# Zero-padded per-head K stacks so that the score matmuls contract over all 128 partitions

A Trainium2 kernel in raw Bass, reviewed for correctness before it was run.

## The reference

~~~python
import numpy as np
import jax
import jax.numpy as jnp
def _softmax(x, axis=-1):
    return jax.nn.softmax(x, axis=axis)
def _gelu(x):
    return jax.nn.gelu(x, approximate=True)
def _silu(x):
    return jax.nn.silu(x)
def _sigmoid(x):
    return jax.nn.sigmoid(x)
def _layernorm(x, axis=-1, eps=1e-05):
    m = jnp.mean(x, axis=axis, keepdims=True)
    v = jnp.var(x, axis=axis, keepdims=True)
    return (x - m) / jnp.sqrt(v + eps)
def _scatter_add(tgt, idx, src, axis=0):
    return tgt.at[idx].add(src)
def _segment_sum(src, seg, n):
    return jax.ops.segment_sum(src, seg, n)
kernel_name = 'mk_macaron_d1_jaxref_r8_cf6bf5'
def setup_inputs(seed: int=0):
    np.random.seed(seed)
    _w = jnp.asarray
    def _L0_attn_setup():
        import jax, jax.numpy as jnp
        import numpy as np
        import math
        EMBED_DIM = 256
        NUM_HEADS = 16
        HEAD_DIM = EMBED_DIM // NUM_HEADS
        ROPE_BASE = 10000.0
        def apply_rope(x):
            B, S, H, D = x.shape
            half = D // 2
            positions = jnp.arange(S, dtype=x.dtype)
            inv_freq = 1.0 / ROPE_BASE ** (jnp.arange(0, D, 2, dtype=x.dtype) / D)
            angles = positions[:, None] * inv_freq[None, :]
            sin = jnp.sin(angles)[None, :, None, :]
            cos = jnp.cos(angles)[None, :, None, :]
            x1, x2 = (x[..., :half], x[..., half:])
            return jnp.concatenate([x1 * cos - x2 * sin, x1 * sin + x2 * cos], axis=-1)
        key = jax.random.key(seed)
        ks = jax.random.split(key, 5)
        B, S, E = (2, 256, EMBED_DIM)
        scale = 1.0 / math.sqrt(E)
        return {'x': jax.random.normal(ks[0], (B, S, E), dtype=jnp.float32), 'wq': jax.random.normal(ks[1], (E, E), dtype=jnp.float32) * scale, 'wk': jax.random.normal(ks[2], (E, E), dtype=jnp.float32) * scale, 'wv': jax.random.normal(ks[3], (E, E), dtype=jnp.float32) * scale, 'wo': jax.random.normal(ks[4], (E, E), dtype=jnp.float32) * scale}
    _L0_attn_in = _L0_attn_setup()
    def _L0_ffn_setup():
        import jax, jax.numpy as jnp
        import numpy as np
        D_MODEL = 256
        D_EXPERT = 1024
        EPS = 1e-08
        def ternary_quant(w):
            scale = jnp.mean(jnp.abs(w)) + EPS
            q = jnp.clip(jnp.round(w / scale), -1.0, 1.0) * scale
            return w + jax.lax.stop_gradient(q - w)
        key = jax.random.key(seed)
        k_x, k_up, k_gate, k_down = jax.random.split(key, 4)
        std_in = 1.0 / np.sqrt(D_MODEL)
        std_exp = 1.0 / np.sqrt(D_EXPERT)
        return {'x': jax.random.normal(k_x, (4, 256, D_MODEL), dtype=jnp.float32), 'W_up': jax.random.normal(k_up, (D_EXPERT, D_MODEL), dtype=jnp.float32) * std_in, 'W_gate': jax.random.normal(k_gate, (D_EXPERT, D_MODEL), dtype=jnp.float32) * std_in, 'W_down': jax.random.normal(k_down, (D_MODEL, D_EXPERT), dtype=jnp.float32) * std_exp}
    _L0_ffn_in = _L0_ffn_setup()
    _d = {'L0_attn_x': _L0_attn_in['x'], 'L0_attn_wq': _L0_attn_in['wq'], 'L0_attn_wk': _L0_attn_in['wk'], 'L0_attn_wv': _L0_attn_in['wv'], 'L0_attn_wo': _L0_attn_in['wo'], 'L0_ffn_W_up': _L0_ffn_in['W_up'], 'L0_ffn_W_gate': _L0_ffn_in['W_gate'], 'L0_ffn_W_down': _L0_ffn_in['W_down']}
    _x0 = _d['L0_attn_x']
    _d['L0_attn_x'] = jax.random.normal(jax.random.fold_in(jax.random.key(seed), 1), (16, 256, 256), dtype=_x0.dtype)
    del _x0
    return _d
def reference(L0_attn_x, L0_attn_wq, L0_attn_wk, L0_attn_wv, L0_attn_wo, L0_ffn_W_up, L0_ffn_W_gate, L0_ffn_W_down):
    def _L0_attn_ref(x, wq, wk, wv, wo):
        import jax, jax.numpy as jnp
        import numpy as np
        import math
        EMBED_DIM = 256
        NUM_HEADS = 16
        HEAD_DIM = EMBED_DIM // NUM_HEADS
        ROPE_BASE = 10000.0
        def apply_rope(x):
            B, S, H, D = x.shape
            half = D // 2
            positions = jnp.arange(S, dtype=x.dtype)
            inv_freq = 1.0 / ROPE_BASE ** (jnp.arange(0, D, 2, dtype=x.dtype) / D)
            angles = positions[:, None] * inv_freq[None, :]
            sin = jnp.sin(angles)[None, :, None, :]
            cos = jnp.cos(angles)[None, :, None, :]
            x1, x2 = (x[..., :half], x[..., half:])
            return jnp.concatenate([x1 * cos - x2 * sin, x1 * sin + x2 * cos], axis=-1)
        B, S, E = x.shape
        H, D = (NUM_HEADS, HEAD_DIM)
        q = (x @ wq).reshape(B, S, H, D)
        k = (x @ wk).reshape(B, S, H, D)
        v = (x @ wv).reshape(B, S, H, D)
        q = apply_rope(q)
        k = apply_rope(k)
        scores = jnp.einsum('bqhd,bkhd->bhqk', q, k) / math.sqrt(D)
        causal = jnp.triu(jnp.full((S, S), -jnp.inf, dtype=x.dtype), k=1)
        scores = scores + causal[None, None, :, :]
        attn = jax.nn.softmax(scores, axis=-1)
        out = jnp.einsum('bhqk,bkhd->bqhd', attn, v).reshape(B, S, E)
        return out @ wo
    def _L0_ffn_ref(x, W_up, W_gate, W_down):
        import jax, jax.numpy as jnp
        import numpy as np
        D_MODEL = 256
        D_EXPERT = 1024
        EPS = 1e-08
        def ternary_quant(w):
            scale = jnp.mean(jnp.abs(w)) + EPS
            q = jnp.clip(jnp.round(w / scale), -1.0, 1.0) * scale
            return w + jax.lax.stop_gradient(q - w)
        wu = ternary_quant(W_up)
        wg = ternary_quant(W_gate)
        wd = ternary_quant(W_down)
        up = jnp.einsum('bsd,ed->bse', x, wu)
        gate = jnp.einsum('bsd,ed->bse', x, wg)
        hidden = jax.nn.silu(up) * gate
        return jnp.einsum('bse,de->bsd', hidden, wd)
    x = L0_attn_x
    x = x + 0.5 * _L0_ffn_ref(_layernorm(x, axis=-1), L0_ffn_W_up, L0_ffn_W_gate, L0_ffn_W_down)
    x = x + _L0_attn_ref(_layernorm(x, axis=-1), L0_attn_wq, L0_attn_wk, L0_attn_wv, L0_attn_wo)
    x = x + 0.5 * _L0_ffn_ref(_layernorm(x, axis=-1), L0_ffn_W_up, L0_ffn_W_gate, L0_ffn_W_down)
    return x
_drawn_inputs = setup_inputs
def setup_inputs(seed=0):
    import zlib
    import numpy as np
    out = dict(_drawn_inputs(seed))
    spreads = {}
    factors = {}
    for name, (base, spread) in spreads.items():
        noise = np.random.default_rng([zlib.crc32(name.encode()), seed]).standard_normal(out[name].shape)
        drawn = base * np.exp(spread * noise) if base else spread * noise
        out[name] = jnp.asarray(drawn.astype(out[name].dtype))
    for name, factor in factors.items():
        out[name] = (out[name] * factor).astype(out[name].dtype)
    return out
~~~

## The kernel before

This version passed the check below.

Parts that the change does not touch are left out, as marked.

~~~python
from contextlib import ExitStack
import numpy as np
import concourse.bass as bass
from concourse import mybir
ALU = mybir.AluOpType
ACT = mybir.ActivationFunctionType
AX = mybir.AxisListType
F32 = mybir.dt.float32
F16 = mybir.dt.float16
BF16 = mybir.dt.bfloat16
I32 = mybir.dt.int32
RMAX = bass.bass_isa.ReduceOp.max
RADD = bass.bass_isa.ReduceOp.add
P = 128
NBATCH = 16
SEQ = 256
E = 256
HID = 1024
HEADS = 16
HD = E // HEADS
NT = SEQ // P
NC = E // P
W = NT * E
CHUNKS = HID // P
ROUNDS = CHUNKS // 2
SLOTS = HEADS // 2
STK = 4 * HD
VW = 2 * HD + 1
X_SCALE = 2.0 ** 11
W_SCALE = 2.0 ** 14
Q_SCALE = 2.0 ** 6
QKV_OUT = Q_SCALE / (X_SCALE * W_SCALE)
LN_EPS = 1e-5
QUANT_EPS = 1e-8
MASKED = -1.5 * 2.0 ** 127
MISC = [
# ... lines 37 to 40 left out
STACK_DVE = ("stack_k0", "stack_q0", "stack_q1")
PE_SLOT = ["scores", "product_v", "misc_a", "transpose_0", "up", "gate", "transpose_1", "misc_b",
           "down"]
PE_OTHER = {
# ... lines 45 to 48 left out
ACT_SLOT = ["misc_a", "prob_hi_0", "tanh", "exps_0", "prob_hi_1", "exps_1", "misc_b", "hidden_hi"]
ACT_OTHER = {
# ... lines 51 to 57 left out
ACT_EXTRA = {
    (3, "hidden_hi"): "rope_hi_0", (4, "hidden_hi"): "rope_hi_1",
}
DVE_SLOT = ["row_max", "pv_inverse", "exp_biases", "pv_add", "misc_a", "pv_scale", "silu", "hidden",
            "prob_lo_1", "misc_b"]
DVE_OTHER = {
# ... lines 64 to 68 left out
DVE_EXTRA = {
# ... lines 70 to 76 left out
POOL_SLOT = [
# ... lines 78 to 86 left out
FIRST_STEP = -1
LOOP_FROM, LOOP_TO = 4, 14
LAST_STEP = NBATCH + 3
# ... lines 90 to 102 left out
class Step:
    def __init__(self, first, i=None):
        self.first, self.i = first, i
        self.parity = first % 2
    def live(self, lag):
        return live(self.first - lag)
    def at(self, count, least=1):
        a = count(self.first)
        if self.i is None:
            return max(a, 0)
        slope = count(self.first + 2) - a
        assert count(self.first + 4) - a == 2 * slope and a >= least
        return self.i * slope + a
def run_steps(engine, body, before={}):
    for t in range(FIRST_STEP, LOOP_FROM):
        if t in before:
            before[t]()
        body(Step(t))
    with engine.Fori(0, (LOOP_TO - LOOP_FROM) // 2) as i:
        body(Step(LOOP_FROM, i))
        body(Step(LOOP_FROM + 1, i))
    for t in range(LOOP_TO, LAST_STEP + 1):
        body(Step(t))
def macaron_kernel(nc, x, wqkvo, w_up_t, w_gate_t, w_down_t, ident, mask, rope_cos, rope_sin, out):
    with ExitStack() as ctx:
        def sb(name, shape, dt=F32):
            return ctx.enter_context(nc.sbuf_tensor(name, shape, dt))
        def ps(name, shape, dt=F32):
            return ctx.enter_context(nc.psum_tensor(name, shape, dt))
        def sem(name):
            return ctx.enter_context(nc.semaphore(name))
        ident_f = sb("ident_f", [P, P])
        ident_h = sb("ident_h", [P, P], F16)
        ident_b = sb("ident_b", [P, P], BF16)
        mask_f = sb("mask_f", [P, 2 * P])
# ... lines 138 to 143 left out
        raw_w = sb("raw_w", [P, NC, 4, E])
        tern_up = sb("tern_up", [P, NC, HID], F16)
        tern_gate = sb("tern_gate", [P, NC, HID], F16)
        tern_down = sb("tern_down", [P, CHUNKS, E], F16)
        below = sb("below", [P, NC * HID], F16)
        w_hi = sb("w_hi", [P, NC, 4, E], F16)
        w_lo = sb("w_lo", [P, NC, 4, E], F16)
        w_absmax = sb("w_absmax", [P, NC * 4])
        w_max = sb("w_max", [P, 4])
# ... lines 153 to 156 left out
        abs_sum = sb("abs_sum", [P, 4])
        abs_sum_all = sb("abs_sum_all", [P, 4])
        tern_scale = sb("tern_scale", [P, 4])
        thr_hi = sb("thr_hi", [P, 4])
        thr_lo = sb("thr_lo", [P, 4])
        scale_prod = sb("scale_prod", [P, 4])
        tanh_scale = sb("tanh_scale", [P, 1])
        down_scale = sb("down_scale", [P, 1])
        exp_scale = sb("exp_scale", [P, 1])
        neg_exp_scale = sb("neg_exp_scale", [P, 1])
        proj_scale = sb("proj_scale", [P, 1])
        minus_half = sb("minus_half", [P, NT])
        xs = sb("xs", [P, NBATCH * W])
        stats = {k: sb(f"stats{k}", [P, NT, 6]) for k in (1, 2, 3)}
        mv = {k: sb(f"mv{k}", [P, NT, 2]) for k in (1, 2, 3)}
        var_s = {k: sb(f"var_s{k}", [P, NT]) for k in (1, 2, 3)}
        rstd = {k: sb(f"rstd{k}", [P, NT]) for k in (1, 2, 3)}
        centred = {k: sb(f"centred{k}", [P, NT, E]) for k in (1, 2)}
        xhat = {k: sb(f"xhat{k}", [P, NT, E]) for k in (1, 2, 3)}
        xt_hi = {k: sb(f"xt_hi{k}", [P, NC, SEQ], F16) for k in (1, 2, 3)}
        xt_lo = {k: sb(f"xt_lo{k}", [P, NC, SEQ], F16) for k in (1, 2, 3)}
        tanh_b = sb("tanh_b", [P, 512])
        silu_b = sb("silu_b", [P, 512])
        hid = sb("hid", [P, 2, 512])
        hid_h = sb("hid_h", [P, 2, 2, SEQ], F16)
        hid_l = sb("hid_l", [P, 2, 2, SEQ], F16)
        qk_rows = sb("qk_rows", [P, NT, 2 * E])
        rope_c = sb("rope_c", [P, NT, 2 * E])
        rope_s = sb("rope_s", [P, NT, 2 * E])
        rope_r = sb("rope_r", [P, NT, 2 * E])
        q_row = sb("q_row", [P, NT, HEADS, 4, HD], F16)
        k_row = sb("k_row", [P, NT, HEADS, 4, HD], F16)
        q_stk = sb("q_stk", [P, 2, SLOTS, SEQ], F16)
        k_stk = sb("k_stk", [P, 2, SLOTS, SEQ], F16)
        v_row = sb("v_row", [P, 2, NT * HEADS, VW], F16)
        neg_max = sb("neg_max", [P, 4])
        exp_bias = sb("exp_bias", [P, 4])
        prob = sb("prob", [P, 2, 2, 384])
        prob_t = sb("prob_t", [P, 2, 384])
        prob_h = sb("prob_h", [P, 2, 2, 384], F16)
        prob_l = sb("prob_l", [P, 2, 2, 384], F16)
        inv_sum = sb("inv_sum", [P, NT, 2, 1])
        pv_sum = sb("pv_sum", [P, NT, 2, HD])
        attn = sb("attn", [P, NT, E])
        attn_h = sb("attn_h", [P, NC, SEQ], F16)
        attn_l = sb("attn_l", [P, NC, SEQ], F16)
        up_ps = ps("up_ps", [P, 512])
        gate_ps = ps("gate_ps", [P, 512])
        down_ps = ps("down_ps", [P, 512])
        score_ps = ps("score_ps", [P, 2, 512])
        probt_ps = ps("probt_ps", [P, 512])
        pv_ps = ps("pv_ps", [P, 512])
        misc_ps = ps("misc_ps", [P, 512])
        misc_h16 = misc_ps[:, :].bitcast(F16)
        x_loaded = [sem("x_even_loaded"), sem("x_odd_loaded")]
        up_loaded, gate_loaded, down_loaded = sem("up_loaded"), sem("gate_loaded"), sem("down_loaded")
        w_loaded, ident_loaded, mask_loaded = sem("w_loaded"), sem("ident_loaded"), sem("mask_loaded")
        rope_loaded, out_stored = sem("rope_loaded"), sem("out_stored")
        abs_done, abs_all, tern_done = sem("abs_done"), sem("abs_all"), sem("tern_done")
        wmax_done, wmax_all, split_done = sem("wmax_done"), sem("wmax_all"), sem("split_done")
        casts_done, ones_done = sem("casts_done"), sem("ones_done")
        scales_done, w_scales_done = sem("scales_done"), sem("w_scales_done")
        below_done = sem("below_done")
        misc_written, scores_done, probt_done = sem("misc_written"), sem("scores_done"), sem("probt_done")
        pv_done, up_done, gate_done = sem("pv_done"), sem("up_done"), sem("gate_done")
        down_done = sem("down_done")
        misc_taken = sem("misc_taken")
        stats_done = {k: sem(f"stats_done{k}") for k in (1, 2, 3)}
        mean_done = {k: sem(f"mean_done{k}") for k in (1, 2, 3)}
        var_done = {k: sem(f"var_done{k}") for k in (1, 2, 3)}
        rstd_done = {k: sem(f"rstd_done{k}") for k in (1, 2, 3)}
        centred_done = {k: sem(f"centred_done{k}") for k in (1, 2)}
        xhat_done = {k: sem(f"xhat_done{k}") for k in (1, 2, 3)}
        xt_hi_done = {k: sem(f"xt_hi_done{k}") for k in (1, 2, 3)}
        tanh_done, silu_done, hid_done = sem("tanh_done"), sem("silu_done"), sem("hid_done")
        hid_h_done, hid_l_done = sem("hid_h_done"), sem("hid_l_done")
        rope_mul_done = sem("rope_mul_done")
        rope_done, row_hi_done = sem("rope_done"), sem("row_hi_done")
        row_lo_done = [[sem(f"{m}_lo_done{tile}") for tile in range(NT)] for m in "qk"]
        v_hi_done = sem("v_hi_done")
        max_done, bias_done = sem("max_done"), sem("bias_done")
        exp_done = [sem("exp_done0"), sem("exp_done1")]
        prob_h_done, prob_t_done = sem("prob_h_done"), sem("prob_t_done")
        prob_l_done = [sem("prob_l_done0"), sem("prob_l_done1")]
        inv_done, pv_sum_done, attn_done = sem("inv_done"), sem("pv_sum_done"), sem("attn_done")
        attn_h_done = sem("attn_h_done")
        ffn1_added, ffn2_added = sem("ffn1_added"), sem("ffn2_added")
        def x_rows(st, lag, lo=0, n=W):
            return xs[:, bass.ds(st.at(lambda t: (t - lag) * W + lo, least=0), n)]
        def copy_stack(engine, st, name, lag, copy):
            tile = int(name[-1])
            stk = q_stk if name.startswith("stack_q") else k_stk
            engine.wait_ge(misc_written, st.at(lambda t: misc_through(t, name)))
            copy(stk[:, (st.first - lag) % 2, :, tile * P:(tile + 1) * P],
                 misc_h16[:, :].rearrange("p (s n) -> p s n", n=P)).then_inc(misc_taken, 1)
        def row_lo(engine, st, tile, m):
            if not st.live(1):
                return
            row, places = ((q_row, slice(1, 3)), (k_row, slice(1, 4, 2)))[m]
            r = rope_r[:, tile, :].rearrange("p (m h d) -> p m h d", m=2, d=HD)[:, m]
            engine.wait_ge(row_hi_done, st.at(lambda t: 4 * (t - 1) + 2 * tile + m + 1))
            engine.tensor_tensor(row[:, tile, :, places, :], r[:, :, None, :].to_broadcast([P, HEADS, 2, HD]),
                                 row[:, tile, :, 0:1, :].to_broadcast([P, HEADS, 2, HD]), ALU.subtract
                                 ).then_inc(row_lo_done[m][tile], 1)
        x_dram = x.rearrange("b (n p) e -> b p n e", p=P)
        out_dram = out.rearrange("b (n p) e -> b p n e", p=P)
        block = ctx.enter_context(nc.Block())
        @block.sync
        def _(sp):
            def rows(b):
                return xs[:, bass.ds(b * W, W)].rearrange("p (n e) -> p n e", n=NT)
            sp.dma_start(rows(0), x_dram[0]).then_inc(x_loaded[0], 16)
            sp.dma_start(raw_up[:, :], w_up_t).then_inc(up_loaded, 16)
            sp.dma_start(raw_down[:, :], w_down_t).then_inc(down_loaded, 16)
            sp.dma_start(rows(1), x_dram[1]).then_inc(x_loaded[1], 16)
            sp.dma_start(cos[:, :, :], rope_cos).then_inc(rope_loaded, 16)
            sp.dma_start(sin[:, :, :], rope_sin).then_inc(rope_loaded, 16)
            with sp.Fori(1, NBATCH // 2) as i:
                for b in range(2):
                    sp.wait_ge(x_loaded[b], i * 16)
                    sp.dma_start(xs[:, bass.ds(i * (2 * W) + b * W, W)].rearrange("p (n e) -> p n e", n=NT),
                                 x_dram[bass.ds(i * 2 + b, 1)].rearrange("o p n e -> (o p) n e")
                                 ).then_inc(x_loaded[b], 16)
            with sp.Fori(0, NBATCH) as b:
                sp.wait_ge(ffn2_added, b + 1)
                sp.dma_start(out_dram[bass.ds(b, 1)].rearrange("o p n e -> (o p) n e"),
                             xs[:, bass.ds(b * W, W)].rearrange("p (n e) -> p n e", n=NT)
                             ).then_inc(out_stored, 16)
            sp.wait_ge(out_stored, 16 * NBATCH)
        @block.tensor
        def _(pe):
            def split_product(dst, pairs, flags):
                for n, (lhs, rhs) in enumerate(pairs):
                    mm = pe.matmul(dst, lhs, rhs, start=flags and n == 0, stop=n == len(pairs) - 1,
                                   skip_group_check=True)
                return mm
            def three(a_hi, a_lo, b_hi, b_lo):
                return [(a_hi, b_hi), (a_hi, b_lo), (a_lo, b_hi)]
            def scores(st, s):
                pe.wait_ge(misc_taken, st.at(lambda t: misc_through(t - 1, "stack_k1")))
                par = st.parity
                for j in range(2):
                    pe.wait_ge(exp_done[j], st.at(lambda t: SLOTS * (t - 2) + s))
                    pe.matmul(score_ps[:, j, P:3 * P], ident_b[:, :], mask_b[:, :], start=True, stop=False,
                              skip_group_check=True)
                    q = q_stk[STK * j:STK * (j + 1), par, s, :]
                    k = k_stk[STK * j:STK * (j + 1), par, s, :]
                    pe.matmul(score_ps[:, j, 0:2 * P], q[:, P:2 * P], k[:, 0:2 * P], start=False, stop=True,
                              skip_group_check=True)
                    mm = pe.matmul(score_ps[:, j, 2 * P:3 * P], q[:, 0:P], k[:, 0:P], start=False, stop=True,
                                   skip_group_check=True)
                mm.then_inc(scores_done, 1)
            def pair_of(s, back):
                return (2, s - back) if s >= back else (3, s - back + SLOTS)
            def product_v(st, s):
                lag, pair = pair_of(s, 2)
                if not st.live(lag):
                    return
                for j in range(2):
                    pe.wait_ge(prob_l_done[j], st.at(lambda t: SLOTS * (t - lag) + pair + 1))
                pe.wait_ge(pv_sum_done, st.at(lambda t: SLOTS * (t - lag) + pair))
                v = v_row[:, (st.first - lag) % 2, :, :].rearrange("p (n h) w -> p n h w", n=NT)
                first = True
                for j in range(2):
                    h = 2 * pair + j
                    for tile, blocks in ((0, [(0, 0)]), (1, [(1, 0), (2, 1)])):
                        dst = pv_ps[:, (2 * tile + j) * VW:(2 * tile + j + 1) * VW]
                        for col, keys in blocks:
                            for part in (prob_h, prob_l):
                                mm = pe.matmul(dst, part[:, pair % 2, j, col * P:(col + 1) * P], v[:, keys, h, :],
                                               start=first, stop=True, skip_group_check=True)
                                first = False
                mm.then_inc(pv_done, 1)
            def transpose_probs(st, s, j):
                lag, pair = pair_of(s, 1)
                if not st.live(lag):
                    return
                pe.wait_ge(exp_done[j], st.at(lambda t: SLOTS * (t - lag) + pair + 1))
                if j == 0:
                    pe.wait_ge(prob_l_done[1], st.at(lambda t: SLOTS * (t - lag) + pair))
                else:
                    pe.wait_ge(prob_t_done, st.at(lambda t: SLOTS * (t - lag) + pair + 1))
                for n, col in enumerate((2, 0, 1)):
# ... lines 340 to 342 left out
            def up_gate(st, s, dst, tern, done, read):
                k, lag, r = (1, 0, s) if s < ROUNDS else (3, 3, s - ROUNDS)
                if not st.live(lag):
                    return
                if st.first == 0 and s == 0:
                    pe.wait_ge(tern_done, 1 if dst is up_ps else 2)
                pe.wait_ge(misc_taken, st.at(
                    lambda t: misc_through(t - 1, "norm1") if k == 1 else misc_through(t, "norm3")))
                pe.wait_ge(read, st.at(lambda t: rounds_before(t, s)))
                for m in range(2):
                    at = (2 * r + m) * P
                    pairs = [(tern[:, c, at:at + P], part[:, c, :]) for c in range(NC)
                             for part in (xt_hi[k], xt_lo[k])]
                    mm = split_product(dst[:, m * SEQ:(m + 1) * SEQ], pairs, m == 0)
                mm.then_inc(done, 1)
            def down(st, s):
                lag, r = [(4, 3), (0, 0), (0, 1), (0, 2), (0, 3), (3, 0), (3, 1), (3, 2)][s]
                if not st.live(lag):
                    return
                if st.first == 0 and s == 1:
                    pe.wait_ge(tern_done, 3)
                pe.wait_ge(hid_l_done, st.at(lambda t: rounds_before(t, s)))
                if r == 0:
                    if lag == 0:
                        pe.wait_ge(ffn2_added, st.at(lambda t: t - 3))
                    else:
                        pe.wait_ge(ffn1_added, st.at(lambda t: min(t + 1, NBATCH)))
                par = r % 2
                for tile in range(NT):
                    pairs = [(part[:, par, m, tile * P:(tile + 1) * P], tern_down[:, 2 * r + m, :])
                             for m in range(2) for part in (hid_h, hid_l)]
                    mm = split_product(down_ps[:, tile * E:(tile + 1) * E], pairs, r == 0 and tile == 0)
                mm.then_inc(down_done, 1)
            def transpose_rows(src):
                for c in range(NC):
                    for tile in range(NT):
                        mm = pe.transpose(misc_ps[:, c * SEQ + tile * P:c * SEQ + (tile + 1) * P],
                                          src[:, tile, c * P:(c + 1) * P], ident_f[:, :])
                return mm
            def misc(st, s, place):
                for name, lag in misc_uses(s, place):
                    if not st.live(lag):
                        continue
                    pe.wait_ge(misc_taken, st.at(lambda t: misc_before(t, name)))
                    if name.startswith("norm"):
                        k = int(name[-1])
                        pe.wait_ge(xhat_done[k], st.at(lambda t: t - lag + 1))
                        mm = transpose_rows(xhat[k])
                    elif name in ("qk0", "qk1"):
                        tile = int(name[-1])
                        pe.wait_ge(split_done, 8)
                        rows = slice(tile * P, (tile + 1) * P)
                        pairs = [p for c in range(NC) for p in three(
                            xt_hi[2][:, c, rows], xt_lo[2][:, c, rows],
# ... lines 397 to 399 left out
                    elif name == "v":
                        for tile in range(NT):
                            rows = slice(tile * P, (tile + 1) * P)
                            pairs = [p for c in range(NC) for p in three(
                                xt_hi[2][:, c, rows], xt_lo[2][:, c, rows], w_hi[:, c, 2, :], w_lo[:, c, 2, :])]
# ... lines 405 to 408 left out
                    elif name == "out_proj":
                        for tile in range(NT):
                            rows = slice(tile * P, (tile + 1) * P)
                            pairs = [p for c in range(NC) for p in three(
                                attn_h[:, c, rows], attn_l[:, c, rows], w_hi[:, c, 3, :], w_lo[:, c, 3, :])]
                            mm = split_product(misc_ps[:, tile * E:(tile + 1) * E], pairs, tile == 0)
                    else:
                        tile = int(name[-1])
                        row = q_row if name.startswith("stack_q") else k_row
                        pe.wait_ge(row_lo_done[int(row is k_row)][tile], st.at(lambda t: t - lag + 1))
                        for pair in range(SLOTS):
                            mm = pe.transpose(misc_h16[:, pair * P:(pair + 1) * P],
                                              row[:, tile, 2 * pair:2 * pair + 2, :, :].rearrange("p h s d -> p (h s d)"),
                                              ident_h[:, :])
# ... lines 423 to 443 left out
        def _(act):
# ... lines 445 to 458 left out
            def misc(st, s, place):
                for name, lag in misc_uses(s, place):
# ... lines 461 to 467 left out
                    elif name in ("qk0", "qk1"):
                        act.wait_ge(misc_written, st.at(lambda t: misc_through(t, name)))
                        act.activation(qk_rows[:, int(name[-1]), :], misc_ps[:, :], ACT.Copy).then_inc(misc_taken, 1)
                    elif name == "v":
                        act.wait_ge(ones_done, 1)
                        act.wait_ge(misc_written, st.at(lambda t: misc_through(t, name)))
                        act.activation(v_row[:, (st.first - lag) % 2, :, 0:HD],
                                       misc_ps[:, :].rearrange("p (m d) -> p m d", d=HD), ACT.Copy,
                                       scale=QKV_OUT).then_inc(v_hi_done, 1)
                    elif name.startswith("stack") and name not in STACK_DVE:
                        copy_stack(act, st, name, lag, lambda dst, src: act.activation(dst, src, ACT.Copy))
            def rope_hi(st, tile):
                if not st.live(1):
# ... lines 481 to 483 left out
                for m, (row, places) in enumerate(((q_row, slice(0, 4, 3)), (k_row, slice(0, 4, 2)))):
                    dst = row[:, tile, :, places, :]
                    src = r[:, m, :, None, :].to_broadcast([P, HEADS, 2, HD])
                    act.activation(dst, src, ACT.Copy).then_inc(row_hi_done, 1)
            def prob_hi(st, s, j):
                lag, pair = (2, s - 1) if s else (3, SLOTS - 1)
# ... lines 490 to 532 left out
        def _(dve):
# ... lines 534 to 615 left out
            def wait_norm_rows(st, k, lag):
                if not st.live(lag):
                    return
                if k == 1:
                    dve.wait_ge(x_loaded[(st.first - lag) % 2], st.at(lambda t: 16 * ((t - lag) // 2) + 16))
                elif k == 2:
                    dve.wait_ge(ffn1_added, st.at(lambda t: t - lag + 1))
                else:
                    dve.wait_ge(misc_taken, st.at(lambda t: misc_through(t, "out_proj")))
            def norm_stats(st, k, lag):
                if st.live(lag):
# ... lines 627 to 640 left out
            def norm_apply(st, k, lag):
# ... lines 642 to 647 left out
                a.then_inc(xhat_done[k], 1)
            def add_residual(st, src, scale, lag, done):
                rows = x_rows(st, lag)
                return dve.scalar_tensor_tensor(out=rows, in0=src[:, :], scalar=scale[:, :], in1=x_rows(st, lag),
# ... lines 652 to 658 left out
            def low_part(st, lag, dst, high, hi_done):
                dve.wait_ge(hi_done, st.at(lambda t: t - lag + 1))
                dve.tensor_tensor(dst[:, :, :].rearrange("p c n -> p (c n)"), misc_ps[:, :],
                                  high[:, :, :].rearrange("p c n -> p (c n)"), ALU.subtract).then_inc(misc_taken, 1)
            def misc(st, s, place):
                for name, lag in misc_uses(s, place):
# ... lines 665 to 673 left out
                    elif name == "v":
                        v = v_row[:, (st.first - lag) % 2, :, :]
                        dve.wait_ge(v_hi_done, st.at(lambda t: t - lag + 1))
                        dve.scalar_tensor_tensor(out=v[:, :, HD:2 * HD],
                                                 in0=misc_ps[:, :].rearrange("p (m d) -> p m d", d=HD),
                                                 scalar=QKV_OUT, in1=v[:, :, 0:HD], op0=ALU.mult,
                                                 op1=ALU.subtract).then_inc(misc_taken, 1)
                    elif name == "out_proj":
                        dve.wait_ge(misc_written, st.at(lambda t: misc_through(t, name)))
                        add_residual(st, misc_ps, proj_scale, lag, misc_taken)
            def row_max(st, s):
                dve.wait_ge(scores_done, st.at(lambda t: SLOTS * (t - 2) + s + 1))
# ... lines 686 to 692 left out
            def pv_parts(s):
                return (2, s - 2) if s >= 2 else (3, s - 2 + SLOTS)
            pv = pv_ps[:, 0:4 * VW].rearrange("p (n j w) -> p n j w", n=NT, j=2)
            def pv_inverse(st, s):
# ... lines 697 to 719 left out
            def prob_lo_1(st, s):
                lag, pair = (2, s - 1) if s else (3, SLOTS - 1)
                if not st.live(lag):
                    return
# ... lines 724 to 726 left out
            def silu(st, s):
                if not st.live(0 if s < ROUNDS else 3):
                    return
                dve.wait_ge(tanh_done, st.at(lambda t: rounds_before(t, s) + 1))
                dve.scalar_tensor_tensor(out=silu_b[:, :], in0=tanh_b[:, :], scalar=1.0, in1=up_ps[:, :],
                                         op0=ALU.add, op1=ALU.mult).then_inc(silu_done, 1)
            def hidden(st, s):
                if not st.live(0 if s < ROUNDS else 3):
                    return
                dve.wait_ge(hid_l_done, st.at(lambda t: rounds_before(t, s) - 1))
# ... lines 737 to 744 left out
            def step(st):
                for s in range(SLOTS):
                    for what in DVE_OTHER.get(s, DVE_SLOT):
                        for extra in DVE_EXTRA.get((s, what), []):
                            if extra == "ffn_added":
                                ffn_added(st, s)
                            elif extra.startswith("lo"):
                                row_lo(dve, st, int(extra[-2]), int(extra[-1]))
                            else:
                                k = int(extra[-1])
                                norm_parts[extra[:-2]](st, k, lag_of_norm[k])
# ... lines 756 to 763 left out
                        elif what == "exp_biases" and st.live(2):
                            exp_biases(st, s)
                    if st.first == 0 and s < ROUNDS:
                        (weight_maxima, weight_powers, split_weights_hi, split_weights_lo)[s]()
            set_up_constants()
            run_steps(dve, step, before={0: set_up_ternary, 1: set_up_casts})
        @block.gpsimd
        def _(pool):
            def rstd_power(st, k, lag):
                if not st.live(lag):
                    return
                pool.wait_ge(var_done[k], st.at(lambda t: t - lag + 1))
                pool.tensor_tensor(rstd[k][:, :], var_s[k][:, :], minus_half[:, :], ALU.pow).then_inc(rstd_done[k], 1)
            def norm_apply(st, k, lag):
                if not st.live(lag):
                    return
                rows = x_rows(st, lag).rearrange("p (n e) -> p n e", n=NT)
                pool.tensor_tensor(centred[k][:, :, :], rows, mv[k][:, :, 0:1].to_broadcast([P, NT, E]), ALU.subtract
                                   ).then_inc(centred_done[k], 1)
                pool.wait_ge(centred_done[k], st.at(lambda t: t - lag + 1))
                pool.wait_ge(rstd_done[k], st.at(lambda t: t - lag + 1))
                pool.tensor_tensor(xhat[k][:, :, :], centred[k][:, :, :], rstd[k][:, :, None].to_broadcast([P, NT, E]),
                                   ALU.mult).then_inc(xhat_done[k], 1)
            def rope_mul(st, tile):
                if not st.live(1):
                    return
                if st.first == 1 and tile == 0:
                    pool.wait_ge(rope_loaded, 32)
                pool.wait_ge(misc_taken, st.at(lambda t: misc_through(t, f"qk{tile}")))
                pool.tensor_tensor(rope_c[:, tile, :], qk_rows[:, tile, :], cos[:, tile, :], ALU.mult)
                pool.tensor_tensor(rope_s[:, tile, :], qk_rows[:, tile, :], sin[:, tile, :], ALU.mult
                                   ).then_inc(rope_mul_done, 1)
            def rope_add(st, tile):
                if not st.live(1):
                    return
                pool.wait_ge(rope_mul_done, st.at(lambda t: 2 * (t - 1) + tile + 1))
                def halves(a):
                    return a[:, tile, :].rearrange("p (h a d) -> p h a d", a=2, d=HD // 2)
                pool.tensor_tensor(halves(rope_r), halves(rope_c), halves(rope_s)[:, :, ::-1, :], ALU.add
                                   ).then_inc(rope_done, 1)
            def prob_lo_0(st, s):
                lag, pair = (2, s - 1) if s else (3, SLOTS - 1)
                if not st.live(lag):
                    return
                pool.wait_ge(prob_t_done, st.at(lambda t: SLOTS * (t - lag) + pair + 1))
                pool.tensor_tensor(prob_l[:, pair % 2, 0, :], prob_t[:, pair % 2, :], prob_h[:, pair % 2, 0, :],
                                   ALU.subtract).then_inc(prob_l_done[0], 1)
            def hidden_lo(st, s):
                if not st.live(0 if s < ROUNDS else 3):
                    return
                pool.wait_ge(hid_h_done, st.at(lambda t: rounds_before(t, s) + 1))
                pool.tensor_tensor(hid_l[:, s % 2, :, :].rearrange("p m n -> p (m n)"), hid[:, s % 2, :],
                                   hid_h[:, s % 2, :, :].rearrange("p m n -> p (m n)"), ALU.subtract
                                   ).then_inc(hid_l_done, 1)
            def step(st):
                lag_of_norm = {1: -1, 2: 0, 3: 3}
                for s in range(SLOTS):
                    if st.first == 0 and s == 1:
                        max_all()
                    for what in POOL_SLOT[s]:
                        if what == "hidden_lo":
                            hidden_lo(st, s)
                        elif what == "prob_lo":
                            prob_lo_0(st, s)
                        elif what.startswith("mul"):
                            rope_mul(st, int(what[-1]))
                        elif what.startswith("add"):
                            rope_add(st, int(what[-1]))
                        elif what.startswith("lo"):
                            row_lo(pool, st, int(what[-2]), int(what[-1]))
                        elif what.startswith("pow"):
                            rstd_power(st, int(what[-1]), lag_of_norm[int(what[-1])])
                        elif what.startswith("apply"):
                            norm_apply(st, int(what[-1]), lag_of_norm[int(what[-1])])
            def sum_all():
                pool.wait_ge(abs_done, 2)
                pool.partition_all_reduce(abs_sum_all[:, 0:2], abs_sum[:, 0:2], P, RADD).then_inc(abs_all, 1)
                pool.wait_ge(abs_done, 3)
                pool.partition_all_reduce(abs_sum_all[:, 2:3], abs_sum[:, 2:3], P, RADD).then_inc(abs_all, 1)
            def max_all():
                pool.wait_ge(wmax_done, 1)
                pool.partition_all_reduce(w_max_all[:, :], w_max[:, :], P, RMAX).then_inc(wmax_all, 1)
            pool.wait_ge(casts_done, 1)
            run_steps(pool, step, before={0: sum_all})
def kernel(L0_attn_x, L0_attn_wq, L0_attn_wk, L0_attn_wv, L0_attn_wo, L0_ffn_W_up, L0_ffn_W_gate, L0_ffn_W_down):
    import concourse.bacc as bacc
    from concourse.bass_utils import run_bass_kernel_spmd
    def rows_to_partitions(a):
        a = np.ascontiguousarray(a)
        return np.ascontiguousarray(a.reshape(a.shape[0] // P, P, a.shape[1]).transpose(1, 0, 2).reshape(P, -1))
    wqkvo = np.stack([rows_to_partitions(w).reshape(P, NC, E)
                      for w in (L0_attn_wq, L0_attn_wk, L0_attn_wv, L0_attn_wo)], axis=2)
    freq = (1.0 / np.float32(10000.0) ** (np.arange(0, HD, 2, dtype=np.float32) / np.float32(HD))).astype(np.float32)
    angle = np.arange(SEQ, dtype=np.float32)[:, None] * freq[None, :]
    s, c = np.sin(angle) * np.float32(QKV_OUT), np.cos(angle) * np.float32(QKV_OUT)
    def table(first_half, second_half):
        head = np.concatenate([first_half, second_half], axis=1).astype(np.float32)
        return np.ascontiguousarray(np.tile(head, (1, 2 * HEADS)).reshape(NT, P, 2 * E).transpose(1, 0, 2))
    future = np.triu(np.full((P, P), MASKED, dtype=np.float32), k=1)
    arrays = {
        "x": np.ascontiguousarray(L0_attn_x),
        "wqkvo": np.ascontiguousarray(wqkvo),
        "w_up_t": rows_to_partitions(np.asarray(L0_ffn_W_up).T),
        "w_gate_t": rows_to_partitions(np.asarray(L0_ffn_W_gate).T),
        "w_down_t": rows_to_partitions(np.asarray(L0_ffn_W_down).T),
        "ident": np.eye(P, dtype=np.float32),
        "mask": np.concatenate([future, future], axis=1),
        "rope_cos": table(c, c),
        "rope_sin": table(s, -s),
    }
    nc = bacc.Bacc("TRN2", target_bir_lowering=False, num_devices=1)
    args = [nc.dram_tensor(n, a.shape, mybir.dt.from_np(a.dtype), kind="ExternalInput").ap() for n, a in arrays.items()]
    out = nc.dram_tensor("out", (NBATCH, SEQ, E), F32, kind="ExternalOutput").ap()
    macaron_kernel(nc, *args, out)
    return run_bass_kernel_spmd(nc, [arrays], core_ids=[0]).results[0]["out"]
~~~

## The change

The score matmuls used to contract over 64 partitions, taking each head's half of `q_stk` and `k_stk`. The change gives every head of a pair its own K operand in `k_pad`, with that head's 64 rows filled and the other 64 rows zero, so one full-height Q stack serves both heads. GpSimd zeroes `k_pad` once at the start. The stack copies then refresh only the live halves, so the zeros stay in place for the whole run.

~~~diff
--- before.py
+++ after.py
@@ -186,9 +186,9 @@
         rope_r = sb("rope_r", [P, NT, 2 * E])
         q_row = sb("q_row", [P, NT, HEADS, 4, HD], F16)
         k_row = sb("k_row", [P, NT, HEADS, 4, HD], F16)
         q_stk = sb("q_stk", [P, 2, SLOTS, SEQ], F16)
-        k_stk = sb("k_stk", [P, 2, SLOTS, SEQ], F16)
+        k_pad = sb("k_pad", [P, 2, SLOTS, 2, SEQ], F16)
         v_row = sb("v_row", [P, 2, NT * HEADS, VW], F16)
         neg_max = sb("neg_max", [P, 4])
         exp_bias = sb("exp_bias", [P, 4])
         prob = sb("prob", [P, 2, 2, 384])
@@ -214,8 +214,9 @@
         rope_loaded, out_stored = sem("rope_loaded"), sem("out_stored")
         abs_done, abs_all, tern_done = sem("abs_done"), sem("abs_all"), sem("tern_done")
         wmax_done, wmax_all, split_done = sem("wmax_done"), sem("wmax_all"), sem("split_done")
         casts_done, ones_done = sem("casts_done"), sem("ones_done")
+        pad_zeroed = sem("pad_zeroed")
         scales_done, w_scales_done = sem("scales_done"), sem("w_scales_done")
         below_done = sem("below_done")
         misc_written, scores_done, probt_done = sem("misc_written"), sem("scores_done"), sem("probt_done")
         pv_done, up_done, gate_done = sem("pv_done"), sem("up_done"), sem("gate_done")
@@ -244,12 +245,21 @@
         def x_rows(st, lag, lo=0, n=W):
             return xs[:, bass.ds(st.at(lambda t: (t - lag) * W + lo, least=0), n)]
         def copy_stack(engine, st, name, lag, copy):
             tile = int(name[-1])
-            stk = q_stk if name.startswith("stack_q") else k_stk
+            par = (st.first - lag) % 2
+            cols = slice(tile * P, (tile + 1) * P)
+            src = misc_h16[:, :].rearrange("p (s n) -> p s n", n=P)
             engine.wait_ge(misc_written, st.at(lambda t: misc_through(t, name)))
-            copy(stk[:, (st.first - lag) % 2, :, tile * P:(tile + 1) * P],
-                 misc_h16[:, :].rearrange("p (s n) -> p s n", n=P)).then_inc(misc_taken, 1)
+            if name.startswith("stack_q"):
+                copy(q_stk[:, par, :, cols], src).then_inc(misc_taken, 1)
+                return
+            if st.first == lag:
+                engine.wait_ge(pad_zeroed, 1)
+            for j in range(2):
+                half = slice(STK * j, STK * (j + 1))
+                c = copy(k_pad[half, par, :, j, cols], src[half])
+            c.then_inc(misc_taken, 1)
         def row_lo(engine, st, tile, m):
             if not st.live(1):
                 return
             row, places = ((q_row, slice(1, 3)), (k_row, slice(1, 4, 2)))[m]
@@ -298,10 +308,10 @@
                 for j in range(2):
                     pe.wait_ge(exp_done[j], st.at(lambda t: SLOTS * (t - 2) + s))
                     pe.matmul(score_ps[:, j, P:3 * P], ident_b[:, :], mask_b[:, :], start=True, stop=False,
                               skip_group_check=True)
-                    q = q_stk[STK * j:STK * (j + 1), par, s, :]
-                    k = k_stk[STK * j:STK * (j + 1), par, s, :]
+                    q = q_stk[:, par, s, :]
+                    k = k_pad[:, par, s, j, :]
                     pe.matmul(score_ps[:, j, 0:2 * P], q[:, P:2 * P], k[:, 0:2 * P], start=False, stop=True,
                               skip_group_check=True)
                     mm = pe.matmul(score_ps[:, j, 2 * P:3 * P], q[:, 0:P], k[:, 0:P], start=False, stop=True,
                                    skip_group_check=True)
@@ -842,8 +852,10 @@
                 pool.partition_all_reduce(abs_sum_all[:, 2:3], abs_sum[:, 2:3], P, RADD).then_inc(abs_all, 1)
             def max_all():
                 pool.wait_ge(wmax_done, 1)
                 pool.partition_all_reduce(w_max_all[:, :], w_max[:, :], P, RMAX).then_inc(wmax_all, 1)
+            pool.memset(k_pad[:, :, :, :, :].rearrange("p a s j n -> p (a s j n)").bitcast(F32), 0.0
+                        ).then_inc(pad_zeroed, 1)
             pool.wait_ge(casts_done, 1)
             run_steps(pool, step, before={0: sum_all})
 def kernel(L0_attn_x, L0_attn_wq, L0_attn_wk, L0_attn_wv, L0_attn_wo, L0_ffn_W_up, L0_ffn_W_gate, L0_ffn_W_down):
     import concourse.bacc as bacc
~~~

## The check

The check is the build for the chip, then a run in the instruction-level simulator with its race detector on. The run must end, and the outputs must be finite and agree with the reference within bounds. The ways it can end:

A. it passes
B. a data race: two accesses to the same memory (SBUF, PSUM or DRAM) that nothing orders, a PSUM bank conflict among them
C. a semaphore race: a wait that different increments can meet, or an increment or clear that is not ordered with a wait and can change what the wait sees
D. deadlock or hang: instructions wait on each other for ever, whether the build finds the cycle, the simulator stops, or the run times out
E. NaN or inf turns up in an output or on the way
F. wrong values: finite, but they differ from the reference by more than the check allows
G. a read of memory that was never written or still holds another tile's data, or an access out of bounds
H. the build refuses the kernel: no space, an operand or instruction that the hardware rules do not allow, or a check of the builder such as low-precision accumulation
I. the chip stops the program with an error

## The review, before the run

**SBUF space.** `k_stk` took 2·8·256·2 = 8 KiB per partition and `k_pad` takes 16 KiB. The visible tensors come to about 170 KB, with `xs` at 32 KiB the largest. The six hidden lines must hold `mask_b`, `cos`, `sin` and the three raw FFN weights, about 33 KB more. The total is near 203,000 bytes. The Trainium skill's SBUF page leaves about 208 KiB (212,992 bytes) after the descriptor scratch. It fits with roughly 10 KB spare, but the hidden declarations make this an estimate.

**Zeros against copies (write after write).** `pool.memset(...)` is the first Pool instruction and increments `pad_zeroed` once. `stack_k0` is copied by VectorE, since it is in `STACK_DVE`, and `stack_k1` by ScalarE. Each engine reaches `if st.first == lag: engine.wait_ge(pad_zeroed, 1)` on its own first live trip, batch 0. The memset covers both parities, so that one wait also protects the next trip. Nothing clears the semaphore and it has only one increment. Pool waits for nothing before the memset, so no cycle can form.

**Zeros and copies against PE reads.** `scores` waits for `misc_through(t - 1, "stack_k1")` on `misc_taken`. That count includes the increments of both K copies, and each of those follows a `pad_zeroed` wait. The zero halves are therefore ordered before the matmuls by transitivity.

**One increment for two copies.** Only the `j = 1` copy carries `c.then_inc(misc_taken, 1)`, so the count per use is still one and every `misc_through` value holds. The `j = 0` copy relies on the engine completing in order, both for its write to `k_pad` and for its read of `misc_ps` before PE overwrites that bank. The PSUM page states that the ScalarE and VectorE queues are strict FIFO. The passing kernel already lets a later increment cover earlier work on one engine: `rope_mul` increments only after `rope_s`, yet `rope_add` reads `rope_c` too. This place deserves the least trust.

**Reuse of a parity.** Step T writes parity (T−1)%2, which `scores` last read at step T−1. The copy waits for `misc_written` of step T's transposes, and PE issues those after all of step T−1's scores. The step T scores read the other parity. This is unchanged from `k_stk`.

**Layout.** The transpose flattens `(h s d)`, so partitions 0–63 hold head 2s and 64–127 hold head 2s+1. The copy puts `src[half]` into `k_pad[half, par, :, j, cols]` on the same partitions. `k_pad[:, par, s, j, :]` is therefore head 2s+j plus 64 zero rows. Both `cols` tiles are written, which makes up the 256 keys that `k[:, 0:2 * P]` reads.

**Uninitialised reads.** The memset view is 8192 F16 per partition, contiguous and taken as 4096 F32, so every byte is covered. All 128 partitions of `q_stk` are written by its full-height copies before `scores`.

**Numerics.** The foreign head contributes finite q times exact 0, so the sums do not change. The start and stop flags are as before: the mask matmul opens each bank, columns 0–127 are then overwritten and 128–383 accumulate.

**Operand rules.** Copies start at partition 0 or 64 with 64 rows, on the same partitions in and out. They read F16 from PSUM and write F16 to SBUF, in three dimensions. Each VectorE copy has a single PSUM input, so the hang involving two SBUF inputs cannot arise. The matmuls are 128×128 stationary by at most 256 columns, within one bank. GpSimd touches only SBUF here.

**Leftover names.** The visible uses of `k_stk` are its declaration, `copy_stack` and `scores`, and all three are replaced.

Chances: A 0.90, B 0.03, C 0.01, D 0.01, E 0.005, F 0.01, G 0.01, H 0.02, I 0.005.

Forecast: A.

## The result

The version passed the check. It also gave the right result on a Trainium2 chip.

## An earlier try

An earlier version of this change failed with a data race:

~~~text
RaceCondition: Serialization hazard (Pool instruction with Q7 core 0 writing SBUF partitions 64-79 then Pool instruction with Q7 core 4 writing SBUF partitions 64-79): the earlier instruction is Pool instruction #5 and engine Pool is only synchronized with Pool instructions through #4 when the current instruction issues; two Q7 cores both reading, or both writing, the same 16 SBUF partitions at the same time can corrupt data and hang the Pool engine (seen on trn2 hardware). Make the Pool engine wait for the earlier instruction's completion before it issues the current one.
Earlier instruction:
I-8493 :  PL Memset out=[dt.float16@k_pad_set+524288:[[8192, 64], [512, 16], [1, 256]]] mode=Const constant=0  update:S[pad_zeroed]++1
Current instruction:
I-8497 :  PL TensorTensor wait:S[var_done1]>=1 out=[dt.float32@rstd1_set:[[2, 128], [1, 2]]] in=[dt.float32@var_s1_set:[[2, 128], [1, 2]], dt.float32@minus_half_set:[[2, 128], [1, 2]]] op=AluOpType.pow  update:S[rstd_done1]++1
~~~

From that version to this one:

~~~diff
--- before.py
+++ after.py
@@ -248,19 +248,19 @@
             tile = int(name[-1])
             par = (st.first - lag) % 2
             cols = slice(tile * P, (tile + 1) * P)
             src = misc_h16[:, :].rearrange("p (s n) -> p s n", n=P)
             engine.wait_ge(misc_written, st.at(lambda t: misc_through(t, name)))
             if name.startswith("stack_q"):
                 copy(q_stk[:, par, :, cols], src).then_inc(misc_taken, 1)
                 return
             if st.first == lag:
-                engine.wait_ge(pad_zeroed, 2)
+                engine.wait_ge(pad_zeroed, 1)
             for j in range(2):
                 half = slice(STK * j, STK * (j + 1))
                 c = copy(k_pad[half, par, :, j, cols], src[half])
             c.then_inc(misc_taken, 1)
         def row_lo(engine, st, tile, m):
             if not st.live(1):
                 return
             row, places = ((q_row, slice(1, 3)), (k_row, slice(1, 4, 2)))[m]
             r = rope_r[:, tile, :].rearrange("p (m h d) -> p m h d", m=2, d=HD)[:, m]
@@ -847,20 +847,20 @@
                             norm_apply(st, int(what[-1]), lag_of_norm[int(what[-1])])
             def sum_all():
                 pool.wait_ge(abs_done, 2)
                 pool.partition_all_reduce(abs_sum_all[:, 0:2], abs_sum[:, 0:2], P, RADD).then_inc(abs_all, 1)
                 pool.wait_ge(abs_done, 3)
                 pool.partition_all_reduce(abs_sum_all[:, 2:3], abs_sum[:, 2:3], P, RADD).then_inc(abs_all, 1)
             def max_all():
                 pool.wait_ge(wmax_done, 1)
                 pool.partition_all_reduce(w_max_all[:, :], w_max[:, :], P, RMAX).then_inc(wmax_all, 1)
-            pool.memset(k_pad[STK:2 * STK, :, :, 0, :], 0.0).then_inc(pad_zeroed, 1)
-            pool.memset(k_pad[0:STK, :, :, 1, :], 0.0).then_inc(pad_zeroed, 1)
+            pool.memset(k_pad[:, :, :, :, :].rearrange("p a s j n -> p (a s j n)").bitcast(F32), 0.0
+                        ).then_inc(pad_zeroed, 1)
             pool.wait_ge(casts_done, 1)
             run_steps(pool, step, before={0: sum_all})
 def kernel(L0_attn_x, L0_attn_wq, L0_attn_wk, L0_attn_wv, L0_attn_wo, L0_ffn_W_up, L0_ffn_W_gate, L0_ffn_W_down):
     import concourse.bacc as bacc
     from concourse.bass_utils import run_bass_kernel_spmd
     def rows_to_partitions(a):
         a = np.ascontiguousarray(a)
         return np.ascontiguousarray(a.reshape(a.shape[0] // P, P, a.shape[1]).transpose(1, 0, 2).reshape(P, -1))
     wqkvo = np.stack([rows_to_partitions(w).reshape(P, NC, E)
~~~

## Which parts matter

Each of these was run through the same check:

- the change without its part at lines 846 to 846 (from `pool.wait_ge(casts_done, 1)`) of the kernel before: deadlocked ("DeadlockException: Deadlock detected! / simulate(): machine quiescent with 11 timeline(s) still parked — deadlock: /   core 0 I-426: parked on SemWait { wait: SyncWait { sync_type: semaphore, id: 129, ant_name: Some("misc_taken"), wait_mode: sem_ge_imm, wait_value: Some(8), wait_reg: None }, receive_overhead_ns: 12 }")

## Why

**Pool memset against the Pool instructions behind it.** The earlier try decides this place. It zeroed only the dead halves with two memsets, `k_pad[STK:2 * STK, :, :, 0, :]` and `k_pad[0:STK, :, :, 1, :]`.

The memset that the message names, the first of the two, starts at element 524288. A row of `k_pad` is 2·8·2·256 = 8192 elements, so that offset is partition 64. The message says Q7 core 0 was writing partitions 64-79 there. The later `pow` on `rstd1` covers 128 partitions, so core 4 writes partitions 64-79 in it.

Pool was "only synchronized with Pool instructions through #4", and the memset was #5. `pool.wait_ge(casts_done, 1)` stands between the two, but it waits for something else. The two instructions share no bytes: `k_pad` and `rstd1` are different tensors. The hazard is two cores on the same 16 partitions.

The passing version writes one memset over all 128 partitions. Core 4 then has partitions 64-79 in both instructions, and one core takes its own work in order. The Trainium skill's GPSIMD Engine Reference page says that consecutive Pool instructions are no barrier between cores, so the matching partition ranges carry the safety.

**Zeros against the live copies.** The full-height memset also writes the halves that the stack copies fill. `engine.wait_ge(pad_zeroed, 1)` orders this on both copying engines, VectorE for `stack_k0` and ScalarE for `stack_k1`. Each waits at batch 0, and the one memset covers both parities, so later batches need no further wait.

**The count.** There is one memset, one increment and a wait for 1. The earlier try had two, two and 2. Keeping the old wait of 2 with the single memset would have stopped both copying engines for ever (not run).

The run without the memset shows the same kind of stop. In `copy_stack` the `pad_zeroed` wait comes before the two K copies, and the second of them carries `c.then_inc(misc_taken, 1)`. With nothing to increment `pad_zeroed`, a copying engine never reaches the `misc_taken` increment of its first K stack. Whatever later needs that count waits for the held copy, as the instruction parked on `misc_taken` at 8 appears to do; the order of the uses that make up that count is in lines left out. The message does not say which engine that instruction belongs to.

**Zeros against the score matmuls.** `scores` waits on `misc_taken` through `stack_k1` of the step before. The copies raise `misc_taken` after their `pad_zeroed` wait, so the zeros are in place by then.

**One increment for two copies.** Only the `j = 1` copy raises `misc_taken`, so every `misc_through` count keeps its value. An increment on each copy would have raised the count by two per use and let later waits pass early (not run). The race detector accepted the single increment.

**Values.** `k_pad[half, par, :, j, cols]` takes `src[half]`, so operand j holds head 2s+j in its own 64 rows and zeros in the others. The other head's half of `q_stk` therefore adds only zero products. Swapping j between the two copies would hand a head its neighbour's scores (not run).

**What is not settled.** The left-out run stopped before any value was compared, so it does not show what unzeroed halves would do to the scores. No run drops the `pad_zeroed` wait. The tool's own remedy, making Pool wait for the memset's completion, was not run either. Between the two tries the partition range, the F32 view and the count changed together; the message points to the range.

## On a chip

This version also gave the right result on a Trainium2 chip, so the simulator's pass is borne out for that run. One right run does not prove that an overlap depending on timing can never occur; for the Pool memset that rests on the matching partition ranges in the code and on the tool message, which says the hazard can corrupt data and hang the Pool engine and was seen on trn2 hardware.

## The review in hindsight

The forecast was right. Two of its steps hold up: the `pad_zeroed` wait on each copying engine's batch 0, and the layout count showing that `k_pad[:, par, s, j, :]` is "head 2s+j plus 64 zero rows".

There is a real gap. On the Pool side the review says that the memset is the first Pool instruction with one increment, that "Pool waits for nothing before the memset, so no cycle can form" and that "GpSimd touches only SBUF here". It never asks what orders the memset against the Pool instructions behind it, though nothing on Pool waits for `pad_zeroed`.

The earlier try failed exactly there. The same reasoning would have let its two half-height memsets through. The closing line was available in the code: the memset spans `k_pad[:, :, :, :, :]`, 128 partitions, as does the `rstd[k][:, :]` pow behind it.

"This place deserves the least trust" went to the single increment for two copies. The precedent given for it, `rope_mul`, runs on Pool, while the copies run on VectorE and ScalarE, so it supports the point only loosely.

## What to carry to other kernels

When an instruction on GpSimd is added, compare its partition range with those of the Pool instructions before and after it that no completion wait separates from it. A range that starts at partition 64 can put a different Q7 core on the same 16 partitions than a full-height instruction does, even when the two share no bytes. The same full range removed this hazard here, but a Pool instruction that reads partitions a different core wrote in the one before still needs that wait. When the number of producers changes, check the wait count with it.
